# Pre-norm tanh RNN followed by SwitchHead mixture-of-experts attention, with residuals

A Trainium2 kernel in Tile, and a series of changes to it. Each change is traced through the code, then its result is given.

The sequence is cut into 128 segments of 16 steps that run side by side: TensorE multiplies by `wh`, VectorE adds `xi` and ScalarE applies tanh. Run `a` estimates the segment ends, run `b` starts from them, and a runtime `If` repeats the run when the two disagree. The attention loop then issues two score tiles per iteration T, copies them into the `ring` tiles in SBUF, keeps a running maximum on VectorE, and some `LAG` iterations later subtracts the maximum, exponentiates and multiplies by the values. The tables `before`, `first_behind` and `behind` place the expert mixing, the gates, the second batch's normalization and the output projection into chosen iterations. Semaphores and slot waits are derived from the accesses to each tile, while `manual_schedule` blocks hold the hand-written order.

## The inputs

The reference program's inputs, by name, type and shape:

~~~text
L0_attn_x: float32 [2, 2048, 256]
L0_attn_Wi: float32 [256, 256]
L0_attn_bi: float32 [256]
L0_attn_Wh: float32 [256, 256]
L0_attn_bh: float32 [256]
L0_ffn_Wq: float32 [256, 512]
L0_ffn_Wk: float32 [256, 512]
L0_ffn_Ws: float32 [256, 40]
L0_ffn_Wd: float32 [256, 40]
L0_ffn_Wv: float32 [5, 256, 64]
L0_ffn_Wo: float32 [5, 64, 256]
~~~

## The kernel

This version passes the check below.

~~~python
from contextlib import ExitStack
import concourse.bass as bass
import concourse.tile as tile
from concourse import mybir
from concourse.masks import make_identity
from concourse._compat import with_exitstack
F32 = mybir.dt.float32
I32 = mybir.dt.int32
AF = mybir.ActivationFunctionType
ALU = mybir.AluOpType
AX = mybir.AxisListType
P = 128
EPS = 1e-5
PSUM = bass.MemoryType.PSUM
@with_exitstack
def rnn_then_switchhead_kernel(
    ctx: ExitStack,
    tc: tile.TileContext,
    x: bass.AP,
    WiT: bass.AP,
    bi: bass.AP,
    WhT: bass.AP,
    bh: bass.AP,
    Wq: bass.AP,
    Wk: bass.AP,
    Ws: bass.AP,
    Wd: bass.AP,
    Wv: bass.AP,
    Wo: bass.AP,
    out: bass.AP,
):
    nc = tc.nc
    B, T, D = x.shape
    E, _, DH = Wv.shape
    H = Wq.shape[1] // DH
    KC = D // P
    NCH = T // P
    NP = H // 2
    QB = 512
    NQ = T // QB
    QS = QB // P
    ED = E * DH
    HE = H * E
    SCALE = float(DH) ** -0.5
    const = ctx.enter_context(tc.tile_pool(name="const", bufs=1))
    keep = ctx.enter_context(tc.tile_pool(name="keep", bufs=1))
    early = ctx.enter_context(tc.tile_pool(name="early", bufs=1))
    rw = ctx.enter_context(ExitStack())
    rconst = rw.enter_context(tc.tile_pool(name="rconst", bufs=1))
    xt = []
    for c in range(NCH):
        t = rconst.tile([P, B, D], F32, tag=f"x{c}", name=f"x{c}")
        xt.append(t)
    dram = ctx.enter_context(tc.tile_pool(name="dram", bufs=1, space=bass.MemoryType.DRAM))
    x1d = dram.tile([NCH, P, B, D], F32, name="x1d")
    yd = dram.tile([B, T // 512, P, 4, E, DH], F32, name="yd")
    xvd = dram.tile([B, NCH // 4, P, 4, DH, E], F32, name="xvd")
    def load_x(c):
        nc.sync.dma_start(
            out=xt[c], in_=x.rearrange("b (n s) d -> s n b d", s=NCH)[c]
        )
    load_x(0)
    wi = rconst.tile([P, KC, D], F32, name="wi")
    wh = rconst.tile([P, KC, D], F32, name="wh")
    bias = rconst.tile([P, 2, KC], F32, name="bias")
    bsum = rconst.tile([P, KC], F32, name="bsum")
    nc.scalar.dma_start(out=wi, in_=WiT.rearrange("(c p) h -> p c h", p=P))
    nc.scalar.dma_start(out=wh, in_=WhT.rearrange("(c p) h -> p c h", p=P))
    with nc.allow_non_contiguous_dma(reason="two columns of biases"):
        nc.scalar.dma_start(out=bias[:, 0, :], in_=bi.rearrange("(c p) -> p c", p=P))
        nc.scalar.dma_start(out=bias[:, 1, :], in_=bh.rearrange("(c p) -> p c", p=P))
    ident = const.tile([P, P], F32, name="ident")
    make_identity(nc, ident)
    for c in range(1, NCH):
        load_x(c)
    wsd = const.tile([P, KC, 2 * HE], F32, name="wsd")
    nc.scalar.dma_start(out=wsd[:, :, 0:HE], in_=Ws.rearrange("(c p) g -> p c g", p=P))
    nc.scalar.dma_start(out=wsd[:, :, HE:], in_=Wd.rearrange("(c p) g -> p c g", p=P))
    wq = const.tile([P, KC, H * DH], F32, name="wq")
    wk = const.tile([P, KC, H * DH], F32, name="wk")
    wv = const.tile([P, KC, E, DH], F32, name="wv")
    wo = const.tile([P, (ED + P - 1) // P, D], F32, name="wo")
    nc.sync.dma_start(out=wq, in_=Wq.rearrange("(c p) h -> p c h", p=P))
    nc.sync.dma_start(out=wk, in_=Wk.rearrange("(c p) h -> p c h", p=P))
    for kc in range(KC):
        nc.sync.dma_start(
            out=wv[:, kc], in_=Wv[:, kc * P : (kc + 1) * P, :].rearrange("e p k -> p e k")
        )
    wo_rows = Wo.rearrange("e k d -> (e k) d")
    o_chunks = [(i, min(P, ED - i)) for i in range(0, ED, P)]
    nc.vector.memset(wo[:, len(o_chunks) - 1, :], 0.0)
    for i, (r0, n) in enumerate(o_chunks):
        nc.sync.dma_start(out=wo[0:n, i, :], in_=wo_rows[r0 : r0 + n, :])
    ones32 = const.tile([P, 32], F32, name="ones32")
    nc.vector.memset(ones32, 1.0)
    ramp = const.tile([P, E], F32, name="ramp")
    for e in range(E):
        nc.vector.memset(ramp[:, e : e + 1], float(e))
    xn2T = keep.tile([P, KC, B, T], F32, name="xn2T")
    gates_all = keep.tile([P, NCH, B, 2 * HE], F32, name="gates_all")
    ps_m = ctx.enter_context(tc.tile_pool(name="ps_m", bufs=2, space=PSUM))
    def misc(shape, nm):
        return ps_m.tile(shape, F32, tag="m", name=nm)
    heads = [(b, h) for b in range(B) for h in range(H)]
    HC = NCH // 2
    k_of, q_of = {}, {}
    def keys(i, part):
        b, h = heads[i]
        if part == 0:
            k_of[i] = early.tile([P, HC, P], F32, tag="k", bufs=2, name=f"k{i}")
        pk = misc([P, HC // 2, P], f"pk{i}_{part}")
        c0 = part * HC
        xc = xn2T[:, :, b, :].rearrange("p k (c o n) -> p k c o n", o=2, n=P)
        for kc in range(KC):
            for o in range(2):
                for g in range(0, DH, 32):
                    at_col = o * DH + g
                    nc.tensor.matmul(
                        pk[at_col : at_col + 32],
                        lhsT=wk[:, kc, h * DH + g : h * DH + g + 32],
                        rhs=xc[:, kc, c0 // 2 : (c0 + HC) // 2, o, :],
                        start=kc == 0,
                        stop=kc == KC - 1,
                        tile_position=(0, at_col),
                    )
        nc.scalar.copy(k_of[i][:, c0 // 2 : (c0 + HC) // 2, :], pk)
    def queries(i, part):
        b, h = heads[i]
        pq = misc([P, QB], f"pq{i}_{part}")
        for kc in range(KC):
            for o in range(2):
                n = 2 * part + o
                for g in range(0, DH, 32):
                    at_col = o * DH + g
                    nc.tensor.matmul(
                        pq[at_col : at_col + 32, :],
                        lhsT=wq[:, kc, h * DH + g : h * DH + g + 32],
                        rhs=xn2T[:, kc, b, n * QB : (n + 1) * QB],
                        start=kc == 0,
                        stop=kc == KC - 1,
                        tile_position=(0, at_col),
                    )
        q = early.tile([P, QB], F32, tag="q", bufs=2, name=f"q{i}_{part}")
        qs = early.tile([P, QB], F32, tag="qs", bufs=2, name=f"qs{i}_{part}")
        nc.scalar.mul(q, pq, SCALE)
        nc.sync.dma_start(out=qs[0:DH, :], in_=q[DH:P, :])
        nc.sync.dma_start(out=qs[DH:P, :], in_=q[0:DH, :])
        q_of[i, 2 * part] = (q, qs)
        q_of[i, 2 * part + 1] = (qs, q)
    def stats(pool, mv, src, nm):
        st = pool.tile([P, 6], F32, tag="ln_st", name=f"st{nm}")
        nc.vector.bn_stats(st, src)
        nc.vector.bn_aggr(mv, st)
    def guess(pool, mv, n, nm):
        neg = pool.tile([P, n], F32, tag=f"ln_m{n}", name=f"m{nm}")
        nc.vector.tensor_scalar(neg, mv[:, :, 0], -1.0, None, ALU.mult)
        v = pool.tile([P, n], F32, tag=f"ln_v{n}", name=f"v{nm}")
        nc.vector.tensor_scalar(v, mv[:, :, 1], EPS, None, ALU.add)
        half = pool.tile([P, n], I32, tag=f"ln_i{n}", name=f"i{nm}")
        nc.vector.tensor_scalar(half, v.bitcast(I32), 1, None, ALU.logical_shift_right)
        y = pool.tile([P, n], I32, tag=f"ln_y{n}", name=f"y{nm}")
        nc.vector.tensor_scalar(y, half, -1.0, float(0x5F3759DF), ALU.mult, ALU.add)
        return neg, v, y.bitcast(F32)
    def newton(pool, v, y, n, steps, nm):
        for k in steps:
            a = pool.tile([P, n], F32, tag=f"ln_a{n}", name=f"a{nm}_{k}")
            nc.vector.scalar_tensor_tensor(a, y, -0.5, y, ALU.mult, ALU.mult)
            h = pool.tile([P, n], F32, tag=f"ln_h{n}", name=f"h{nm}_{k}")
            nc.vector.tensor_tensor(h, a, v, ALU.mult)
            z = pool.tile([P, n], F32, tag=f"ln_z{n}", name=f"z{nm}_{k}")
            nc.vector.scalar_tensor_tensor(z, h, 1.5, y, ALU.add, ALU.mult)
            y = z
        return y
    def scales(pool, mv, n, nm):
        neg, v, y = guess(pool, mv, n, nm)
        return neg, newton(pool, v, y, n, range(3), nm)
    def normalize(dst, src, neg, y, k, eng=nc.gpsimd):
        eng.tensor_scalar(
            dst, src, neg[:, k : k + 1], y[:, k : k + 1], ALU.add, ALU.mult
        )
    def choose(pool, b, c0, n, half, nm, logits):
        gl = gates_all[:, c0 : c0 + n, b, half * HE : (half + 1) * HE]
        g = gl.rearrange("p c (h e) -> p c h e", e=E)
        nc.scalar.copy(logits, gl)
        g0 = logits.rearrange("p c (h e) -> p c h e", e=E)
        rank = pool.tile([P, n, H, E], F32, tag="rank", bufs=1, name=f"rank{nm}")
        nc.gpsimd.tensor_copy(
            rank.rearrange("p c h e -> p (c h) e"),
            ramp.unsqueeze(1).to_broadcast([P, n * H, E]),
        )
        if not half:
            sg = pool.tile([P, n, HE], F32, tag="sg", bufs=2, name=f"sg{nm}")
            nc.scalar.activation(sg, gl, AF.Tanh, scale=0.5)
        later = []
        for d in range(1, E):
            a = pool.tile([P, n, H, E - d], F32, tag=f"later{d}", bufs=1 + (d > 1), name=f"lt{nm}_{d}")
            nc.vector.tensor_tensor(a, g0[:, :, :, d:E], g[:, :, :, 0 : E - d], ALU.is_gt)
            later.append(a)
        def count(d):
            lo, hi = rank[:, :, :, 0 : E - d], rank[:, :, :, d:E]
            nc.gpsimd.tensor_tensor(lo, lo, later[d - 1], ALU.add)
            nc.gpsimd.tensor_tensor(hi, hi, later[d - 1], ALU.subtract)
        def take():
            rank_ = rank.rearrange("p c h e -> p c (h e)")
            if half:
                nc.gpsimd.tensor_scalar(gl, rank_, 1.5, None, ALU.is_lt)
                return
            nc.gpsimd.tensor_scalar(sg, sg, 0.5, 0.5, ALU.mult, ALU.add)
            nc.gpsimd.tensor_scalar(rank_, rank_, 1.5, None, ALU.is_lt)
            nc.gpsimd.tensor_tensor(gl, rank_, sg, ALU.mult)
        return [lambda d=d: count(d) for d in range(1, E)] + [take]
    S = NCH
    NS = P
    NEWTON = 3
    rst = rw.enter_context(tc.tile_pool(name="rst", bufs=1))
    xi = rst.tile([P, KC, S, B, NS], F32, name="xi")
    hs = rst.tile([P, KC, S, B, NS], F32, name="hs")
    ends = rst.tile([P, KC, B, NS + 1], F32, name="ends")
    ones = rst.tile([P, 1], F32, name="ones")
    nc.gpsimd.memset(ends, 0.0)
    nc.gpsimd.memset(ones, 1.0)
    with tc.tile_pool(name="prep", bufs=3) as pp, tc.tile_pool(
        name="lna", bufs=3
    ) as lnp, tc.tile_pool(name="ps_xi", bufs=3, space=PSUM) as ps_xi, tc.tile_pool(
        name="ps_t", bufs=3, space=PSUM
    ) as ps_t, tc.manual_schedule():
        norm_of, turned = {}, {}
        def measure(c0, n):
            mv = pp.tile([P, n * B, 2], F32, tag=f"mv{n}", name=f"mva{c0}")
            for c in range(c0, c0 + n):
                for b in range(B):
                    stats(lnp, mv[:, (c - c0) * B + b, :], xt[c][:, b, :], f"a{c}_{b}")
            neg, y = scales(lnp, mv, n * B, f"a{c0}")
            for c in range(c0, c0 + n):
                norm_of[c] = neg, y, (c - c0) * B
        def turn_in(c):
            neg, y, k = norm_of.pop(c)
            xn = pp.tile([P, B, D], F32, tag="xn", bufs=2, name=f"xn{c}")
            tp = ps_t.tile([P, KC, B, P], F32, tag="tp", name=f"tpa{c}")
            for b in range(B):
                normalize(xn[:, b, :], xt[c][:, b, :], neg, y, k + b)
                for kc in range(KC):
                    nc.tensor.transpose(tp[:, kc, b, :], xn[:, b, kc * P : (kc + 1) * P], ident)
            turned[c] = pp.tile([P, KC, B, P], F32, tag="xnT", bufs=2, name=f"xnT{c}")
            nc.scalar.copy(turned[c], tp)
        def project_in(c):
            xnT = turned.pop(c)
            for mc in range(KC):
                px = ps_xi.tile([P, B, P], F32, tag="px", name=f"px{c}_{mc}")
                for kc in range(KC):
                    nc.tensor.matmul(
                        px.rearrange("p b n -> p (b n)"),
                        lhsT=wi[:, kc, mc * P : (mc + 1) * P],
                        rhs=xnT[:, kc].rearrange("p b n -> p (b n)"),
                        start=kc == 0,
                        stop=kc == KC - 1,
                    )
                nc.scalar.activation(xi[:, mc, c], px, AF.Identity, bias=bsum[:, mc : mc + 1])
        groups, c0 = [], 0
        for n in (1, 1, 2, 3, 4, 5):
            groups.append((c0, n))
            c0 += n
        assert c0 == NCH
        measure(*groups.pop(0))
        nc.vector.tensor_tensor(bsum, bias[:, 0, :], bias[:, 1, :], ALU.add)
        for c in range(NCH):
            while groups and groups[0][0] <= c + 2:
                measure(*groups.pop(0))
            if c == 0:
                turn_in(0)
                project_in(0)
            if c + 1 < NCH:
                turn_in(c + 1)
            if c:
                project_in(c)
    TOL = 4 * 2.0**-23
    GC = NCH // 2
    SKIP = 3
    EARLY = S - 1
    sp = rw.enter_context(tc.tile_pool(name="step", bufs=3))
    lnp = rw.enter_context(tc.tile_pool(name="ln", bufs=2))
    ps_t = ctx.enter_context(ExitStack())
    pst = ps_t.enter_context(tc.tile_pool(name="ps_tb", bufs=2, space=PSUM))
    mv2 = [sp.tile([P, GC, 2], F32, tag=f"mv{g}", bufs=1, name=f"mvb{g}") for g in range(2)]
    tp_of, root_of = {}, {}
    def step(nm, s, prev, h, ps_h):
        for b in range(B):
            if prev is None:
                for mc in range(KC):
                    nc.scalar.activation(h[:, mc, b, :], xi[:, mc, s, b, :], AF.Tanh)
                continue
            pre = sp.tile([P, KC, NS], F32, tag=f"pre{b}", name=f"pre{nm}_{s}_{b}")
            for mc in range(KC):
                ph = ps_h.tile([P, NS], F32, tag=f"ph{b}_{mc}", name=f"ph{nm}_{s}_{b}_{mc}")
                for kc in range(KC):
                    nc.tensor.matmul(
                        ph,
                        lhsT=wh[:, kc, mc * P : (mc + 1) * P],
                        rhs=prev(kc, b),
                        start=kc == 0,
                        stop=kc == KC - 1,
                    )
                nc.vector.tensor_tensor(pre[:, mc, :], ph, xi[:, mc, s, b, :], ALU.add)
                nc.scalar.activation(h[:, mc, b, :], pre[:, mc, :], AF.Tanh)
    def run(nm, from_zero, keep_states, ps_h, beside=None):
        prev = None if from_zero else (lambda kc, b: ends[:, kc, b, 0:NS])
        for s in range(SKIP if from_zero else 0, S):
            if keep_states:
                h = hs[:, :, s]
            elif s == S - 1:
                h = ends[:, :, :, 1:]
            else:
                h = sp.tile([P, KC, B, NS], F32, tag="h", name=f"h{nm}_{s}")
            step(nm, s, prev, h, ps_h)
            if beside:
                beside(s)
            prev = lambda kc, b, h=h: h[:, kc, b, :]
    def turn_back(c, nm, eng=None):
        tp = pst.tile([P, B, KC, P], F32, tag="tp", name=f"tpb{nm}{c}")
        for b in range(B):
            for kc in range(KC):
                nc.tensor.transpose(tp[:, b, kc, :], hs[:, kc, c, b, :], ident)
        tp = tp.rearrange("p b c d -> p b (c d)")
        if eng is nc.vector:
            nc.vector.tensor_tensor(xt[c], xt[c], tp, ALU.add)
        else:
            hv = sp.tile([P, B, D], F32, tag="hv", bufs=2, name=f"hv{nm}{c}")
            nc.scalar.copy(hv, tp)
            nc.gpsimd.tensor_tensor(xt[c], xt[c], hv, ALU.add)
        nc.sync.dma_start(out=x1d[c], in_=xt[c])
    def stats_back(c, nm):
        stats(lnp, mv2[c // GC][:, c % GC, :], xt[c][:, 0, :], f"b{nm}{c}")
    def roots(mv, n, nm, pool=lnp, split=False):
        ps = misc([P, 4, n], f"rt{nm}")
        m, v, z = ps[:, 0], ps[:, 1], (ps[:, 2], ps[:, 3])
        r = pool.tile([P, 6, n], F32, tag=f"root{n}", bufs=2 if pool is lnp else 1, name=f"root{nm}")
        half, a, i = r[:, 3], r[:, 4], r[:, 5].bitcast(I32)
        nc.vector.tensor_scalar(m, mv[:, :, 0], -1.0, None, ALU.mult)
        nc.vector.tensor_scalar(v, mv[:, :, 1], EPS, None, ALU.add)
        nc.vector.tensor_scalar(half, v, -0.5, None, ALU.mult)
        nc.vector.tensor_scalar(i, v.bitcast(I32), 1, None, ALU.logical_shift_right)
        y = z[0]
        nc.vector.tensor_scalar(y.bitcast(I32), i, -1.0, float(0x5F3759DF), ALU.mult, ALU.add)
        nc.vector.tensor_copy(r[:, 0], m)
        yield
        for k in range(NEWTON):
            if y is None:
                z = misc([P, 2, n], f"ru{nm}")
                y = z[:, 0]
                nc.vector.tensor_copy(y, r[:, 1])
                z = y, z[:, 1]
            nc.vector.tensor_tensor(a, half, y, ALU.mult)
            nc.vector.tensor_tensor(a, a, y, ALU.mult)
            o = z[1] if y is z[0] else z[0]
            nc.vector.scalar_tensor_tensor(o, a, 1.5, y, ALU.add, ALU.mult)
            y = o
            if split and k == 0:
                nc.vector.tensor_copy(r[:, 1], y)
                y = None
            yield
        nc.vector.tensor_copy(r[:, 1], y)
        nc.vector.tensor_tensor(r[:, 2], r[:, 0], y, ALU.mult)
        yield r[:, 0], r[:, 1], r[:, 2]
    def norm_back(c, nm, eng):
        neg, y, off = root_of[c // GC]
        xn = sp.tile([P, 2, D], F32, tag="xn2", bufs=GC // 2, name=f"xn2{nm}_{c}")
        for o in range(2):
            x1, k = xt[c + o][:, 0, :], c % GC + o
            if eng[o] is nc.scalar:
                nc.scalar.activation(
                    xn[:, o, :], x1, AF.Identity, bias=off[:, k : k + 1], scale=y[:, k : k + 1]
                )
            else:
                normalize(xn[:, o, :], x1, neg, y, k, eng[o])
        return xn
    def turn_norm(c, xn, nm):
        tp = pst.tile([P, KC, 2, P], F32, tag="tp", name=f"tpc{nm}{c}")
        for o in range(2):
            for kc in range(KC):
                nc.tensor.transpose(tp[:, kc, o, :], xn[:, o, kc * P : (kc + 1) * P], ident)
        nc.scalar.copy(
            xn2T[:, :, 0, c * P : (c + 2) * P], tp.rearrange("p k o n -> p k (o n)")
        )
    pool2 = (nc.gpsimd, nc.gpsimd)
    xn_of = {}
    def beside(s):
        if s >= 1:
            turn_back(s - 1, "b")
        if s >= 2:
            stats_back(s - 2, "b")
        if s == GC + 2:
            root_of["todo"] = roots(mv2[0], GC, "b")
            next(root_of["todo"])
            next(root_of["todo"])
        if s == GC + 3:
            next(root_of["todo"])
            next(root_of["todo"])
        if s == GC + 4:
            *_, root_of[0] = root_of["todo"]
        if s >= GC + 4:
            c = 2 * (s - GC - 4)
            xn_of[c] = norm_back(c, "b", (nc.scalar, nc.gpsimd))
    def logits(c0, nm, between=None):
        pg = misc([P, 4, 2 * HE], f"pg{nm}{c0}")
        for c in range(c0, c0 + 4):
            for kc in range(KC):
                nc.tensor.matmul(
                    pg[:, c - c0, :],
                    lhsT=xn2T[:, kc, 0, c * P : (c + 1) * P],
                    rhs=wsd[:, kc, :],
                    start=kc == 0,
                    stop=kc == KC - 1,
                )
            if between and c == c0 + 1:
                between()
        nc.scalar.copy(gates_all[:, c0 : c0 + 4, 0, :], pg)
    with tc.tile_pool(name="ps_h", bufs=1, space=PSUM) as ps_h:
        with tc.manual_schedule():
            run("a", True, False, ps_h)
            run("b", False, True, ps_h, beside)
            N = KC * B * NS
            off = sp.tile([P, KC, B, NS], F32, tag="off", bufs=1, name="off")
            nc.vector.tensor_tensor(off, hs[:, :, S - 1], ends[:, :, :, 1:], ALU.subtract)
            good = sp.tile([P, KC, B, NS], F32, tag="good", bufs=1, name="good")
            nc.vector.tensor_scalar(good, off, TOL, None, ALU.is_le)
            nc.vector.scalar_tensor_tensor(good, off, -TOL, good, ALU.is_ge, ALU.mult)
            count = sp.tile([P, 1], F32, tag="count", bufs=1, name="count")
            nc.vector.tensor_reduce(count, good.rearrange("p c b n -> p (c b n)"), AX.X, ALU.add)
            turn_norm(0, xn_of.pop(0), "b")
            turn_back(S - 1, "b", nc.vector)
            for c in range(2, GC, 2):
                turn_norm(c, xn_of.pop(c), "b")
            pc = misc([1, 1], "pc")
            logits(
                0, "b",
                lambda: nc.tensor.matmul(pc, lhsT=count, rhs=ones, start=True, stop=True),
            )
            stats_back(EARLY - 1, "b")
            again = sp.tile([1, 1], I32, tag="again", bufs=1, name="again")
            nc.vector.tensor_scalar(again, pc, float(P * N) - 0.5, None, ALU.is_lt)
        flag = nc.values_load(again[0:1, 0:1], min_val=0, max_val=1)
        with tc.If(flag > 0):
            for c in range(S):
                load_x(c)
            with tc.For_i(0, NS - 1, 1):
                nc.vector.tensor_copy(ends[:, :, :, 1:], hs[:, :, S - 1])
                run("c", False, True, ps_h)
            for c in range(S):
                turn_back(c, "c")
                if c < EARLY:
                    stats_back(c, "c")
            *_, root_of[0] = roots(mv2[0], GC, "c")
            for c in range(0, GC, 2):
                turn_norm(c, norm_back(c, "c", pool2), "c")
            logits(0, "c")
    with tc.manual_schedule():
        stats_back(S - 1, "d")
        *_, root_of[1] = roots(mv2[1], GC, "d")
        for c in range(GC, S, 2):
            xn_of[c] = norm_back(c, "d", (nc.vector, nc.gpsimd))
        queries(0, 0)
        keys(0, 0)
        logits(4, "d")
        for c in range(GC, S, 2):
            turn_norm(c, xn_of.pop(c), "d")
    ps_t.close()
    rw.close()
    U_T = NCH // 4
    LAG = U_T + 2
    RING = (LAG + 4, LAG + 3)
    big = ctx.enter_context(tc.tile_pool(name="big", bufs=1))
    ap = ctx.enter_context(tc.tile_pool(name="attn", bufs=2))
    four = ctx.enter_context(tc.tile_pool(name="four", bufs=1))
    ps_s = ctx.enter_context(tc.tile_pool(name="ps_s", bufs=2, space=PSUM))
    ps_o = ctx.enter_context(tc.tile_pool(name="ps_o", bufs=1, space=PSUM))
    units = [(i, n) for i in range(len(heads)) for n in range(NQ)]
    NT = len(units) * U_T
    v_of, xq_of, y_of = {}, {}, {}
    ring, m_of, mm_of, mx_of, top_of, o_of, den_of = {}, {}, {}, {}, {}, {}, {}
    def by_quarters(dst, b, c, w):
        for kc in range(KC):
            for g in range(0, P, 32):
                nc.tensor.matmul(
                    dst[g : g + 32],
                    lhsT=xn2T[:, kc, b, c * P + g : c * P + g + 32],
                    rhs=w[:, kc],
                    start=kc == 0,
                    stop=kc == KC - 1,
                    tile_position=(0, g),
                )
    def experts(b, c):
        pv = misc([P, E, DH], f"pv{b}_{c}")
        by_quarters(pv.rearrange("p e k -> p (e k)"), b, c, wv.rearrange("p c e k -> p c (e k)"))
        xw = ap.tile([P, DH, E], F32, tag="xw", bufs=2, name=f"xw{b}_{c}")
        nc.scalar.copy(xw, pv.rearrange("p e k -> p k e"))
        nc.sync.dma_start(out=xvd[b, c // 4, :, c % 4], in_=xw)
    def first_experts(c):
        part = c // 4
        if c % 4 == 0:
            tag = ("y", "y", "xq", "pro")[part]
            xq_of[0, part] = four.tile([P, 4, DH, E], F32, tag=tag, bufs=1 + (tag == "y"), name=f"xf{part}")
        xq = xq_of[0, part]
        pv = ps_o.tile([P, E, DH], F32, tag="d", name=f"pvf{c}") if c % 2 else misc([P, E, DH], f"pvf{c}")
        by_quarters(pv.rearrange("p e k -> p (e k)"), 0, c, wv.rearrange("p c e k -> p c (e k)"))
        nc.scalar.copy(xq[:, c % 4], pv.rearrange("p e k -> p k e"))
        if c % 4 == 3:
            nc.sync.dma_start(out=xvd[0, part], in_=xq)
    def fetch(i, part):
        xq = four.tile([P, 4, DH, E], F32, tag="xq", bufs=1, name=f"xq{i}_{part}")
        nc.sync.dma_start(out=xq, in_=xvd[heads[i][0], part])
        xq_of[i, part] = xq
    def mix(i, part):
        b, h = heads[i]
        if part == 0:
            v_of[i] = ap.tile([P, NCH, DH], F32, tag="v", name=f"v{i}")
        w = gates_all[:, 4 * part : 4 * part + 4, b, h * E : (h + 1) * E]
        wp = misc([P, 4, E], f"wp{i}_{part}")
        nc.vector.tensor_copy(wp, w)
        xq = xq_of[i, part]
        nc.vector.tensor_tensor(
            xq, xq, wp.unsqueeze(2).to_broadcast([P, 4, DH, E]), ALU.mult
        )
    def mix_sum(i, part):
        xq = xq_of.pop((i, part))
        nc.vector.tensor_reduce(v_of[i][:, 4 * part : 4 * part + 4, :], xq, AX.X, ALU.add)
    def scores(t):
        i, n = units[t // HC]
        c = t % HC
        ss = ps_s.tile([P, 2, QB], F32, tag="s", name=f"s{t}")
        for o in range(2):
            half = slice(o * DH, (o + 1) * DH)
            nc.tensor.matmul(
                ss[:, o, :],
                lhsT=k_of[i][half, c, :],
                rhs=q_of[i, n][o][half, :],
                start=True,
                stop=True,
            )
        return ss
    def stage(t, ss):
        p = ap.tile([P, 2, QB], F32, tag=f"p{t % 2}", bufs=RING[t % 2], name=f"p{t}")
        nc.scalar.copy(p, ss)
        ring[t] = p
    def largest(t, ss):
        u, c = t // HC, t % HC
        if c == 1:
            m_of[u] = ap.tile([P, 2, QB], F32, tag="mx", bufs=1, name=f"m{u}")
        m = m_of[u]
        if c != HC - 2:
            nc.vector.tensor_tensor(m, ss, ring[t - 1] if c == 1 else m, ALU.max)
            return
        half = misc([P, QB], f"mh{u}")
        nc.vector.tensor_tensor(half, ss[:, 0, :], m[:, 0, :], ALU.max)
        nc.vector.tensor_tensor(m[:, 1, :], ss[:, 1, :], m[:, 1, :], ALU.max)
        mm_of[u] = ap.tile([P, QB], F32, tag="mm", bufs=1, name=f"mm{u}")
        nc.vector.tensor_tensor(mm_of[u], half, m[:, 1, :], ALU.max)
        m_of.pop(u)
    def turn_max(u):
        pm = misc([P, QS, P], f"pm{u}")
        mm = mm_of.pop(u)
        for s in range(QS):
            nc.tensor.transpose(pm[:, s, :], mm[:, s * P : (s + 1) * P], ident)
        mx_of[u] = (pm, ap.tile([P, QS], F32, tag="mq", name=f"mq{u}"))
    def reduce_max(u):
        pm, mq = mx_of[u]
        nc.vector.tensor_reduce(mq, pm, AX.X, ALU.max)
    def spread_max(u):
        _, mq = mx_of.pop(u)
        if u == len(units) - 1:
            pt = ps_s.tile([P, 2, QB], F32, tag="s", name=f"pt{u}")[:, 0, :]
            pt = pt.rearrange("p (s q) -> p s q", q=P)
        else:
            pt = misc([P, QS, P], f"pt{u}")
        for s in range(QS):
            nc.tensor.transpose(pt[:, s, :], mq[:, s : s + 1].to_broadcast([P, P]), ident)
        pt = pt.rearrange("p s q -> p (s q)")
        top_of[u] = (pt, ap.tile([P, QB], F32, tag="top", name=f"top{u}"))
        nc.scalar.copy(top_of[u][1], pt)
    def subtract(t):
        u, c = t // HC, t % HC
        p = ring[t]
        last = u == len(units) - 1 and c % 2 == 0
        eng, top = (nc.vector, top_of[u][0]) if c < 2 or last else (nc.gpsimd, top_of[u][1])
        eng.tensor_tensor(p, p, top.unsqueeze(1).to_broadcast([P, 2, QB]), ALU.subtract)
    def exponential(t):
        nc.scalar.activation(ring[t], ring[t], AF.Exp)
    def products(t):
        u, c = t // HC, t % HC
        i, _ = units[u]
        if c == 0:
            o_of[u] = ps_o.tile([P, QB], F32, tag="o", name=f"o{u}")
        for o in range(2):
            for g in range(0, DH, 32):
                at_col = o * DH + g
                nc.tensor.matmul(
                    o_of[u][at_col : at_col + 32, :],
                    lhsT=v_of[i][:, 2 * c + o, g : g + 32],
                    rhs=ring[t][:, o, :],
                    start=c == 0,
                    stop=c == HC - 1,
                    tile_position=(0, at_col),
                )
    def fold(t):
        nc.gpsimd.dma_start(out=ring[t], in_=ring.pop(t + 1), accum_op=ALU.add)
    def sums(t, t1, first, last):
        u = t // HC
        if first:
            den_of[u] = ps_o.tile([P, QB], F32, tag="d", name=f"d{u}")
        for g in range(4):
            nc.tensor.matmul(
                den_of[u][32 * g : 32 * (g + 1), :],
                lhsT=ones32,
                rhs=ring[(t, t1)[g // 2]][:, g % 2, :],
                start=first,
                stop=last,
                tile_position=(0, 32 * g),
            )
        ring.pop(t)
        ring.pop(t1)
    def take(u):
        o = o_of.pop(u)
        os = ap.tile([P, QB], F32, tag="os", bufs=1, name=f"os{u}")
        nc.scalar.copy(os[0:DH, :], o[0:DH, :])
        nc.vector.tensor_tensor(os[0:DH, :], o[DH:P, :], os[0:DH, :], ALU.add)
        o_of["s", u] = os
    def take_sums(u):
        d, os = den_of.pop(u), o_of["s", u]
        nc.scalar.copy(os[DH:P, :], d[DH:P, :])
        nc.vector.tensor_tensor(os[DH:P, :], d[0:DH, :], os[DH:P, :], ALU.add)
    def weigh(u):
        i, n = units[u]
        b, h = heads[i]
        os = o_of.pop(("s", u))
        po = misc([P, QS, P], f"po{u}")
        for s in range(QS):
            nc.tensor.transpose(po[:, s, :], os[:, s * P : (s + 1) * P], ident)
        den = ap.tile([P, QS], F32, tag="den", name=f"den{u}")
        nc.vector.tensor_reduce(
            den, po.rearrange("p s (g r) -> p s g r", r=32)[:, :, 2:4, 0], AX.X, ALU.add
        )
        rec = po[:, :, DH + 1 : DH + 2]
        nc.vector.reciprocal(rec, den.unsqueeze(2))
        mask = gates_all[:, n * QS : (n + 1) * QS, b, HE + h * E : HE + (h + 1) * E]
        mr = ap.tile([P, QS, E], F32, tag="mr", name=f"mr{u}")
        nc.vector.tensor_tensor(mr, rec.to_broadcast([P, QS, E]), mask, ALU.mult)
        return po, mr
    def masked(dst, po, mr, s, n):
        nc.vector.tensor_tensor(
            dst,
            po[:, s : s + n, 0:DH].unsqueeze(2).to_broadcast([P, n, E, DH]),
            mr[:, s : s + n].unsqueeze(3).to_broadcast([P, n, E, DH]),
            ALU.mult,
        )
    def close(u):
        i, n = units[u]
        b, h = heads[i]
        po, mr = weigh(u)
        pr = four.tile([P, QS, E, DH], F32, tag="pro", bufs=1, name=f"pro{u}")
        masked(pr, po, mr, 0, QS)
        o_of["p", u] = pr
    def fetch_y(u):
        i, n = units[u]
        b, _ = heads[i]
        y_of[b, n] = four.tile([P, QS, E, DH], F32, tag="y", bufs=2, name=f"y{b}_{n}")
        nc.sync.dma_start(out=y_of[b, n], in_=yd[b, n])
    def close_last(u):
        i, n = units[u]
        b, _ = heads[i]
        po, mr = weigh(u)
        y = y_of[b, n]
        pr = four.tile([P, QS, E, DH], F32, tag="pro", bufs=1, name=f"pro{u}")
        for s in range(QS):
            masked(pr[:, s : s + 1], po, mr, s, 1)
            nc.vector.tensor_tensor(y[:, s], y[:, s], pr[:, s], ALU.add)
    def gather(u):
        i, n = units[u]
        b, h = heads[i]
        pr = o_of.pop(("p", u))
        if h == 0:
            nc.sync.dma_start(out=yd[b, n], in_=pr)
        elif h < H - 1:
            nc.gpsimd.dma_start(out=yd[b, n], in_=pr, accum_op=ALU.add)
        else:
            y = y_of[b, n]
            nc.gpsimd.tensor_tensor(y, y, pr, ALU.add)
    yT_of = {"n": 0}
    yT_all = [big.tile([P, len(o_chunks), P], F32, name=f"yT{k}") for k in range(2)]
    for yT in yT_all:
        nc.gpsimd.memset(yT[:, len(o_chunks) - 1, :], 0.0)
    def turn_out(b, c):
        yf = y_of[b, c // QS][:, c % QS].rearrange("p e k -> p (e k)")
        py = misc([P, len(o_chunks), P], f"py{b}_{c}")
        for k, (r0, m) in enumerate(o_chunks):
            nc.tensor.transpose(py[0:m, k, :], yf[:, r0 : r0 + m], ident)
        yT = yT_all[yT_of["n"] % 2]
        yT_of["n"] += 1
        full = sum(m == P for _, m in o_chunks)
        nc.scalar.copy(yT[:, 0:full, :], py[:, 0:full, :])
        for k, (r0, m) in enumerate(o_chunks):
            if m < P:
                nc.scalar.copy(yT[0:m, k, :], py[0:m, k, :])
        z = ap.tile([P, D], F32, tag="z", name=f"z{b}_{c}")
        nc.sync.dma_start(out=z, in_=x1d[c, :, b, :])
        yT_of[b, c] = (yT, z)
    def project_out(b, c):
        yT, z = yT_of.pop((b, c))
        pz = misc([P, D], f"pz{b}_{c}")
        for k, (r0, m) in enumerate(o_chunks):
            for g in range(0, P, 32):
                nc.tensor.matmul(
                    pz[g : g + 32],
                    lhsT=yT[:, k, g : g + 32],
                    rhs=wo[:, k, :],
                    start=k == 0,
                    stop=k == len(o_chunks) - 1,
                    tile_position=(0, g),
                )
        nc.vector.tensor_tensor(z, pz, z, ALU.add)
        nc.sync.dma_start(out=out[b].rearrange("(n s) d -> s n d", s=NCH)[c], in_=z)
    late = {}
    def load_late(b, c):
        late["x", c] = ap.tile([P, D], F32, tag="xl", name=f"xl{b}_{c}_{len(late)}")
        nc.sync.dma_start(out=late["x", c], in_=x1d[c, :, b, :])
    def stats_late(b, c):
        if c == 0:
            late["mv"] = ap.tile([P, NCH, 2], F32, tag="mvl", bufs=1, name=f"mvl{b}")
        stats(ap, late["mv"][:, c, :], late["x", c], f"l{b}_{c}")
    def scales_late(b, part):
        if part == 0:
            late["r"] = roots(late["mv"], NCH, f"l{b}", ap, True)
            next(late["r"])
            next(late["r"])
        else:
            *_, late["s"] = late["r"]
    def normalize_late(b, c):
        normalize(late["x", c], late["x", c], *late["s"][:2], c)
    def turn_late(b, c):
        tp = misc([P, KC, P], f"tpl{b}_{c}")
        for kc in range(KC):
            nc.tensor.transpose(tp[:, kc, :], late["x", c][:, kc * P : (kc + 1) * P], ident)
        nc.scalar.copy(xn2T[:, :, b, c * P : (c + 1) * P], tp)
    def logits_late(b, c):
        pg = misc([P, 2 * HE], f"pgl{b}_{c}")
        by_quarters(pg, b, c, wsd)
        nc.scalar.copy(gates_all[:, c, b, :], pg)
    def logits_first(c0):
        pg = misc([P, 4, 2 * HE], f"pgf{c0}")
        for c in range(c0, c0 + 4):
            for kc in range(KC):
                nc.tensor.matmul(
                    pg[:, c - c0, :],
                    lhsT=xn2T[:, kc, 0, c * P : (c + 1) * P],
                    rhs=wsd[:, kc, :],
                    start=kc == 0,
                    stop=kc == KC - 1,
                )
        nc.scalar.copy(gates_all[:, c0 : c0 + 4, 0, :], pg)
    def gates(b, part, half, at_once):
        logits = misc([P, HC, HE], f"lg{b}_{part}_{half}")
        todo = choose(ap, b, part * HC, HC, half, f"{b}_{part}_{half}", logits)
        for f in todo if at_once else ():
            f()
        late["c"] = [] if at_once else todo
    def gates_go_on():
        late["c"].pop(0)()
    before, first_behind, behind = {}, {}, {}
    def at(table, T, f, *a):
        table.setdefault(T, []).append(lambda: f(*a))
    H_T = NQ * U_T
    for part in range(2):
        at(behind, part, logits_first, HC + 4 * part)
    for part in range(2):
        at(behind, 1 + part, gates, 0, part, 0, True)
        at(behind, 4 + 6 * part, gates, 0, part, 1, False)
        for k in range(E):
            at(behind, 5 + 6 * part + k, gates_go_on)
    for i, (b, h) in enumerate(heads):
        T0 = i * H_T
        if i == 0:
            at(before, 0, keys, 0, 1)
            for c in range(NCH):
                at(behind, (c + 2) // 3, first_experts, c)
        else:
            at(before, T0 - 2 * U_T + 2, keys, i, 0)
            at(before, T0 - 2 * U_T + 3, queries, i, 0)
            at(before, T0 - U_T + 2, keys, i, 1)
        at(before, T0 + 2, queries, i, 1)
        for part in range(4):
            if i == 0:
                at(behind, (3, 5, 6, 7)[part], mix, i, part)
                at(behind, (3, 5, 6, 7)[part], mix_sum, i, part)
            else:
                T = max(T0 + U_T * (part - 3) + 2, LAG + 2)
                at(behind, T - 1, fetch, i, part)
                at(behind, T, mix, i, part)
                at(before, T + 1, mix_sum, i, part)
        if h == H - 3 and b + 1 < B:
            for c in range(NCH):
                T = T0 + c // 2 * U_T + 1
                at(before if c % 2 else behind, T + c % 2, experts, b + 1, c)
    for b in range(1, B):
        T0 = (b - 1) * H * H_T + 2 * LAG + 3
        for c in range(NCH):
            T = T0 + c // 2 * U_T
            at(behind, T - 2 + c % 2, load_late, b, c)
            at(behind, T, stats_late, b, c)
        T0 += NCH // 2 * U_T
        for part in range(2):
            at(behind, T0 + 3, scales_late, b, part)
            T0 += U_T
        for c in range(NCH):
            T = T0 + c // 2 * U_T + c % 2
            at(behind, T - 2, load_late, b, c)
            at(behind, T, normalize_late, b, c)
            at(behind, T + 2, turn_late, b, c)
            at(behind if c % 2 else before, T + 3, logits_late, b, c)
        T0 += 2 * NCH + U_T
        for part in range(2):
            for half in range(2):
                at(behind, T0, gates, b, part, half, False)
                for k in range(E):
                    at(behind, T0 + 1 + k, gates_go_on)
                T0 += 2 * U_T
        assert T0 <= b * H * H_T
    for u, (i, n) in enumerate(units):
        b, h = heads[i]
        T1 = (u + 1) * U_T
        at(first_behind, T1, spread_max, u)
        outs = [(b, n * QS + s) for s in range(QS)]
        if u == len(units) - 1:
            outs = [(b, c) for c in range(n * QS - QS, n * QS + QS)]
            todo = [(turn_out, *outs[0])]
            for k, o in enumerate(outs):
                todo += [(turn_out, *x) for x in outs[k + 1 : k + 2]] + [(project_out, *o)]
            at(behind, T1 + LAG - 1, fetch_y, u)
            for x in todo[:3] + [(take_sums, u), (close_last, u)] + todo[3:]:
                at(behind, T1 + LAG, *x)
            continue
        at(behind, T1 + LAG + 1, take_sums, u)
        at(behind, T1 + LAG + 2, close, u)
        at(behind, T1 + LAG + 3, gather, u)
        if h == H - 1:
            at(behind, T1 + LAG, fetch_y, u)
            if u < len(units) - 2:
                T = T1 + LAG + 4
                for o, t, p in zip(outs, (0, 1, 3, 3), (1, 2, 3, 4)):
                    at(before if o[1] % QS == 2 else behind, T + t, turn_out, *o)
                    at(behind if o[1] % QS == 2 else before, T + p, project_out, *o)
    with tc.manual_schedule():
        for T in range(NT + LAG + 1):
            new = (2 * T, 2 * T + 1) if T < NT else ()
            sub = [t for t in (2 * (T - LAG + 1), 2 * (T - LAG + 1) + 1) if 0 <= t < 2 * NT]
            old = [t for t in (2 * (T - LAG), 2 * (T - LAG) + 1) if 0 <= t < 2 * NT]
            u_old = (T - LAG) // U_T - 1
            done = (T - LAG) % U_T == 0 and 0 <= u_old < len(units)
            fresh = sub and sub[0] % HC == 0
            if done:
                take(u_old)
            if old:
                exponential(old[1])
            ss = [scores(t) for t in new]
            if new:
                stage(new[0], ss[0])
            if T % U_T == 0:
                if new:
                    stage(new[1], ss[1])
                if 0 < T <= NT:
                    turn_max(T // U_T - 1)
                    reduce_max(T // U_T - 1)
                if new:
                    largest(new[1], ss[1])
            elif new:
                largest(new[1], ss[1])
                stage(new[1], ss[1])
            if fresh:
                subtract(sub[0])
            if T % U_T and new:
                largest(new[0], ss[0])
            if fresh:
                subtract(sub[1])
            if sub and not fresh:
                subtract(sub[0])
            k = T - LAG
            if 0 < k < NT - U_T + 1:
                fold(2 * (k - 1))
            if sub and not fresh:
                subtract(sub[1])
            for f in before.pop(T, []):
                f()
            for t in old:
                products(t)
            if 3 <= k and k % 2 and k - 3 < NT - U_T:
                t = 2 * (k - 3)
                sums(t, t + 2, t % HC == 0, t % HC != 0)
            if NT - 2 <= k < NT:
                t0 = 2 * (NT - U_T)
                for t in range(t0, t0 + 4, 2) if k == NT - 2 else ():
                    sums(t, t + 1, t == t0, False)
                sums(2 * k, 2 * k + 1, False, k == NT - 1)
            if sub:
                exponential(sub[0])
            for f in first_behind.pop(T, []) + behind.pop(T, []):
                f()
        assert not before and not behind and not first_behind
def kernel(
    L0_attn_x,
    L0_attn_Wi,
    L0_attn_bi,
    L0_attn_Wh,
    L0_attn_bh,
    L0_ffn_Wq,
    L0_ffn_Wk,
    L0_ffn_Ws,
    L0_ffn_Wd,
    L0_ffn_Wv,
    L0_ffn_Wo,
):
    import numpy as np
    import concourse.bacc as bacc
    from concourse.bass_utils import run_bass_kernel_spmd
    ins = {
        "x": L0_attn_x,
        "WiT": np.asarray(L0_attn_Wi).T,
        "bi": L0_attn_bi,
        "WhT": np.asarray(L0_attn_Wh).T,
        "bh": L0_attn_bh,
        "Wq": L0_ffn_Wq,
        "Wk": L0_ffn_Wk,
        "Ws": L0_ffn_Ws,
        "Wd": L0_ffn_Wd,
        "Wv": L0_ffn_Wv,
        "Wo": L0_ffn_Wo,
    }
    nc = bacc.Bacc("TRN2", target_bir_lowering=False, num_devices=1)
    arrays, args = {}, []
    for name, a in ins.items():
        a = np.ascontiguousarray(a)
        arrays[f"in_{name}"] = a
        args.append(
            nc.dram_tensor(f"in_{name}", a.shape, mybir.dt.from_np(a.dtype), kind="ExternalInput").ap()
        )
    o = nc.dram_tensor("out_0", tuple(L0_attn_x.shape), F32, kind="ExternalOutput").ap()
    with tile.TileContext(nc) as tc:
        rnn_then_switchhead_kernel(tc, *args, o)
    r = run_bass_kernel_spmd(nc, [arrays], core_ids=[0])
    return r.results[0]["out_0"]
~~~

## The check

Each version is built for the chip and then run in the instruction-level simulator with its race detector on. The run must end, and the outputs must be finite and agree with the reference within bounds. A version can fail by a data race (a PSUM bank conflict among them), a semaphore race, a deadlock, NaN or inf, wrong values, a read of memory that it has not written, or a refusal by the build. The simulator fills memory that was never written with NaN and refuses most reads of bytes that still belong to an earlier tile. Tile gives a tile its slot at its first write; tiles of one tag take their slots in the order in which the code first writes them, while other ready work may be reordered; a deadlock over slots is found when the kernel is built.

## Change 1, to the kernel above

~~~diff
--- before.py
+++ after.py
@@ -883,8 +883,11 @@
             k = T - LAG
             if 0 < k < NT - U_T + 1:
                 fold(2 * (k - 1))
-            if sub and not fresh:
+            if sub and not fresh and T < NT + LAG - 2:
                 subtract(sub[1])
+            if T == NT + LAG - 3:
+                subtract(sub[0] + 2)
+                subtract(sub[1] + 2)
             for f in before.pop(T, []):
                 f()
             for t in old:
@@ -897,8 +900,13 @@
                 for t in range(t0, t0 + 4, 2) if k == NT - 2 else ():
                     sums(t, t + 1, t == t0, False)
                 sums(2 * k, 2 * k + 1, False, k == NT - 1)
-            if sub:
+            if sub and T < NT + LAG - 2:
                 exponential(sub[0])
+            if NT < T < NT + LAG - 2:
+                exponential(sub[1])
+            if T == NT + LAG - 3:
+                exponential(sub[0] + 2)
+                exponential(sub[1] + 2)
             for f in first_behind.pop(T, []) + behind.pop(T, []):
                 f()
         assert not before and not behind and not first_behind
~~~

Near the end of the attention loop, the change issues the subtraction and exponential for the final pair of score tiles earlier and adds earlier exponentials for `sub[1]`. Two things are to be checked: whether every tile in `ring` passes through `exponential` exactly once before `products` reads it, and whether `subtract` is applied exactly once to each tile of the final pair.

`exponential` works in place: `nc.scalar.activation(ring[t], ring[t], AF.Exp)`. With NCH = 16, `U_T` is 4 and `LAG` is 6, and `old[1]` of iteration T+1 is `sub[1]` of iteration T. The added lines exponentiate tiles 2NT-7, 2NT-5 and 2NT-3 at T = NT+1, NT+2 and NT+3, and tile 2NT-1 as `sub[1] + 2` at NT+3. The line `if old:` with `exponential(old[1])` is untouched, so at NT+2 to NT+5 it runs on the same four tiles again, ahead of `products`. The exponential of a value in (0, 1] lies between 1 and e, so the odd tiles of the last unit carry nearly flat weights.

For the final pair, both subtractions are issued at NT+3. At NT+4 `sub` is that pair again. The guard stops `subtract(sub[1])`, but `subtract(sub[0])` still stands under `if sub and not fresh:`. Tile 2NT-2 therefore loses the maximum a second time, after its exponential.

The double exponential comes first, at NT+2. Both faults spoil the last unit's query rows in the last batch.

Verdict: it gives wrong values.

Result: the version gave wrong values.

~~~text
output 0 (2, 2048, 256): relative error 9.160e-02 (under 2e-2 is asked for); farthest at (1, 1565, 104): -0.48829126358032227 for 2.5378317832946777
~~~

## Change 2, to the kernel above

~~~diff
--- before.py
+++ after.py
@@ -193,7 +193,7 @@
             nc.scalar.activation(sg, gl, AF.Tanh, scale=0.5)
         later = []
         for d in range(1, E):
-            a = pool.tile([P, n, H, E - d], F32, tag=f"later{d}", bufs=1 + (d > 1), name=f"lt{nm}_{d}")
+            a = pool.tile([P, n, H, E - d], F32, tag=f"later{d}", bufs=1 + (1 < d < 4), name=f"lt{nm}_{d}")
             nc.vector.tensor_tensor(a, g0[:, :, :, d:E], g[:, :, :, 0 : E - d], ALU.is_gt)
             later.append(a)
         def count(d):
@@ -663,7 +663,7 @@
         b, _ = heads[i]
         y_of[b, n] = four.tile([P, QS, E, DH], F32, tag="y", bufs=2, name=f"y{b}_{n}")
         nc.sync.dma_start(out=y_of[b, n], in_=yd[b, n])
-    def close_last(u):
+    def close_last(u, outs):
         i, n = units[u]
         b, _ = heads[i]
         po, mr = weigh(u)
@@ -672,6 +672,11 @@
         for s in range(QS):
             masked(pr[:, s : s + 1], po, mr, s, 1)
             nc.vector.tensor_tensor(y[:, s], y[:, s], pr[:, s], ALU.add)
+        for s in range(QS):
+            turn_out(*outs[s], True)
+            if s:
+                project_out(*outs[s - 1])
+        project_out(*outs[-1])
     def gather(u):
         i, n = units[u]
         b, h = heads[i]
@@ -687,9 +692,13 @@
     yT_all = [big.tile([P, len(o_chunks), P], F32, name=f"yT{k}") for k in range(2)]
     for yT in yT_all:
         nc.gpsimd.memset(yT[:, len(o_chunks) - 1, :], 0.0)
-    def turn_out(b, c):
+    def turn_out(b, c, spare=False):
         yf = y_of[b, c // QS][:, c % QS].rearrange("p e k -> p (e k)")
-        py = misc([P, len(o_chunks), P], f"py{b}_{c}")
+        if spare:
+            py = ps_s.tile([P, 2, QB], F32, tag="s", name=f"py{b}_{c}")[:, 0, : len(o_chunks) * P]
+            py = py.rearrange("p (k n) -> p k n", n=P)
+        else:
+            py = misc([P, len(o_chunks), P], f"py{b}_{c}")
         for k, (r0, m) in enumerate(o_chunks):
             nc.tensor.transpose(py[0:m, k, :], yf[:, r0 : r0 + m], ident)
         yT = yT_all[yT_of["n"] % 2]
@@ -699,7 +708,7 @@
         for k, (r0, m) in enumerate(o_chunks):
             if m < P:
                 nc.scalar.copy(yT[0:m, k, :], py[0:m, k, :])
-        z = ap.tile([P, D], F32, tag="z", name=f"z{b}_{c}")
+        z = ap.tile([P, D], F32, tag="z", bufs=3, name=f"z{b}_{c}")
         nc.sync.dma_start(out=z, in_=x1d[c, :, b, :])
         yT_of[b, c] = (yT, z)
     def project_out(b, c):
@@ -828,24 +837,33 @@
         at(first_behind, T1, spread_max, u)
         outs = [(b, n * QS + s) for s in range(QS)]
         if u == len(units) - 1:
-            outs = [(b, c) for c in range(n * QS - QS, n * QS + QS)]
-            todo = [(turn_out, *outs[0])]
-            for k, o in enumerate(outs):
-                todo += [(turn_out, *x) for x in outs[k + 1 : k + 2]] + [(project_out, *o)]
-            at(behind, T1 + LAG - 1, fetch_y, u)
-            for x in todo[:3] + [(take_sums, u), (close_last, u)] + todo[3:]:
-                at(behind, T1 + LAG, *x)
+            at(behind, T1 + LAG - 2, fetch_y, u)
+            at(behind, T1 + LAG, take_sums, u)
             continue
         at(behind, T1 + LAG + 1, take_sums, u)
+        if h == H - 1:
+            at(behind, T1 + LAG, fetch_y, u)
+        if u == len(units) - 2:
+            at(behind, T1 + LAG + 1, close, u)
+            at(behind, T1 + LAG + 1, gather, u)
+            continue
         at(behind, T1 + LAG + 2, close, u)
+        if u == len(units) - 3:
+            at(behind, T1 + LAG + 2, gather, u)
+            continue
         at(behind, T1 + LAG + 3, gather, u)
         if h == H - 1:
-            at(behind, T1 + LAG, fetch_y, u)
-            if u < len(units) - 2:
-                T = T1 + LAG + 4
-                for o, t, p in zip(outs, (0, 1, 3, 3), (1, 2, 3, 4)):
-                    at(before if o[1] % QS == 2 else behind, T + t, turn_out, *o)
-                    at(behind if o[1] % QS == 2 else before, T + p, project_out, *o)
+            T = T1 + LAG + 4
+            for o, t, p in zip(outs, (0, 1, 3, 3), (1, 2, 3, 4)):
+                at(before if o[1] % QS == 2 else behind, T + t, turn_out, *o)
+                at(behind if o[1] % QS == 2 else before, T + p, project_out, *o)
+    last = [(B - 1, c) for c in range(NCH - 3 * QS, NCH)]
+    for k in range(0, 2 * QS, 2):
+        T = NT + 2 + k // 2
+        for o in last[k : k + 2]:
+            at(behind, T, turn_out, *o, o[1] % 2 == 0)
+            at(behind if T == NT + LAG - 1 else before, T + 1, project_out, *o)
+    at(behind, NT + LAG, close_last, len(units) - 1, last[2 * QS :])
     with tc.manual_schedule():
         for T in range(NT + LAG + 1):
             new = (2 * T, 2 * T + 1) if T < NT else ()
@@ -856,7 +874,7 @@
             fresh = sub and sub[0] % HC == 0
             if done:
                 take(u_old)
-            if old:
+            if old and T < NT + 2:
                 exponential(old[1])
             ss = [scores(t) for t in new]
             if new:
@@ -878,13 +896,16 @@
                 largest(new[0], ss[0])
             if fresh:
                 subtract(sub[1])
-            if sub and not fresh:
+            if sub and not fresh and T < NT + LAG - 2:
                 subtract(sub[0])
             k = T - LAG
             if 0 < k < NT - U_T + 1:
                 fold(2 * (k - 1))
-            if sub and not fresh:
+            if sub and not fresh and T < NT + LAG - 2:
                 subtract(sub[1])
+            if T == NT + LAG - 3:
+                subtract(sub[0] + 2)
+                subtract(sub[1] + 2)
             for f in before.pop(T, []):
                 f()
             for t in old:
@@ -897,8 +918,13 @@
                 for t in range(t0, t0 + 4, 2) if k == NT - 2 else ():
                     sums(t, t + 1, t == t0, False)
                 sums(2 * k, 2 * k + 1, False, k == NT - 1)
-            if sub:
+            if sub and T < NT + LAG - 2:
                 exponential(sub[0])
+            if NT < T < NT + LAG - 2:
+                exponential(sub[1])
+            if T == NT + LAG - 3:
+                exponential(sub[0] + 2)
+                exponential(sub[1] + 2)
             for f in first_behind.pop(T, []) + behind.pop(T, []):
                 f()
         assert not before and not behind and not first_behind
~~~

The change reschedules the final subtractions, exponentials and output chunks, moves some transposes into `ps_s`, and alters the slot counts of `z` and `later{d}`. Two things are to be checked: whether every tile in `ring` gets one `subtract` and one `exponential` before `products`, and whether each `py` tile under tag `s` takes a slot only after `subtract` has finished reading `pt{u}` there.

The last unit owns tiles 2NT-8 to 2NT-1, and `LAG` is 6. `exponential(old[1])` now stops after T = NT+1, where it takes 2NT-9. At NT+1 to NT+3, `sub[0]` and `sub[1]` are subtracted and exponentiated, which covers 2NT-8 to 2NT-3. At NT+3 the `+ 2` lines do the same for 2NT-2 and 2NT-1. At NT+4 the guards `T < NT + LAG - 2` stop both subtractions and the exponential, and at NT+5 `sub` is empty. Each tile gets one of each, and `products` reads the final pair at NT+5.

Tag `s` has two slots, and `spread_max` writes `pt` into one at NT. Its last reader is the Vector `subtract` of 2NT-2, issued at NT+3 before `behind` runs. Chunk 4's `py`, at NT+2, takes the slot which the score tiles left. Chunk 6's `py` is issued in `behind` at NT+3, after every reader of `pt` and after chunk 4's copies. A slot's release covers all its accessors, and these are all traced earlier, so the waits point backwards only. The last three units still call `fetch_y` before `gather` or `close_last`, and these before `turn_out` of their chunks; the `y` tile fetched at NT+4 follows the last reader of the one two units earlier, at NT+3.

Verdict: it passes the check.

Result: the version passed the check.

## Change 3, on top of change 2

~~~diff
--- before.py
+++ after.py
@@ -708,7 +708,7 @@
         for k, (r0, m) in enumerate(o_chunks):
             if m < P:
                 nc.scalar.copy(yT[0:m, k, :], py[0:m, k, :])
-        z = ap.tile([P, D], F32, tag="z", bufs=3, name=f"z{b}_{c}")
+        z = ap.tile([P, D], F32, tag="z", name=f"z{b}_{c}")
         nc.sync.dma_start(out=z, in_=x1d[c, :, b, :])
         yT_of[b, c] = (yT, z)
     def project_out(b, c):
~~~

The change removes `bufs=3` from the `z` tile in `turn_out`, so the tag uses the default two slots of pool `ap`. Two things are to be checked: whether `turn_out` and `project_out` are ordered so that at most two `z` tiles are ever needed at once, and whether each `x1d` load into `z` follows the store to `out` that reads that slot.

`turn_out` first writes `z` by the load from `x1d`; `project_out` adds `pz` into it and stores it. In the version it starts from, chunks 4 and 5 are turned in `behind` at NT+2 and both projected in `before` at NT+3, ahead of chunks 6 and 7. The same holds up to chunks 10 and 11, whose `project_out` calls were put into `behind` at NT+6 ahead of `close_last`. That function turns 12 and 13, projects 12, turns 14, projects 13, turns 15, then projects 14 and 15. No more than two `z` tiles lie between the two calls, and earlier units hold one at a time.

Chunk 12 reuses the slot of 10, and 14 that of 12; in each case the store is issued on `nc.sync` before the load. The Trainium skill ("DMA: Bandwidth & Descriptors") says that only a completion semaphore orders two DMAs. The slot's release supplies that wait, because it depends on every accessor, the store included. The awaited store stands ahead of the load in the queue, so the load is held but no circle of waits arises.

Verdict: it passes the check.

Result: the version passed the check.

## Change 4, to the kernel above

~~~diff
--- before.py
+++ after.py
@@ -193,7 +193,7 @@
             nc.scalar.activation(sg, gl, AF.Tanh, scale=0.5)
         later = []
         for d in range(1, E):
-            a = pool.tile([P, n, H, E - d], F32, tag=f"later{d}", bufs=1 + (d > 1), name=f"lt{nm}_{d}")
+            a = pool.tile([P, n, H, E - d], F32, tag=f"later{d}", bufs=1 + (1 < d < 4), name=f"lt{nm}_{d}")
             nc.vector.tensor_tensor(a, g0[:, :, :, d:E], g[:, :, :, 0 : E - d], ALU.is_gt)
             later.append(a)
         def count(d):
~~~

The change reduces the `later{d}` tiles with `d` of four or more from two slots to one. Two things are to be checked: whether `gates_go_on` issues every pending `count` before the next `choose` writes a `later{d}` tile of the same tag, and whether the Vector write into the reused slot waits for the GpSimd reads in `count` without a cycle of waits.

`choose` writes `later1`, `later2` and so on with Vector, and returns the `count` calls followed by `take`. In the first batch's half 0, `gates` has `at_once` true, so all of them are issued inside the call, at T = 1 and again at T = 2. For half 1 the calls of `gates` stand at T = 4 and T = 10, and `gates_go_on` pops one entry per iteration from T = 5 and T = 11. `count(4)` is the fourth pop, at T = 8, ahead of T = 10. For later batches `gates` stands at T0, `count(4)` at T0+4 and the next `gates` at T0+8. Every reader of `later4` is issued before the next tile of that tag.

With one slot, the next Vector `is_gt` into `later4` waits for the two GpSimd instructions of `count(4)`, since a release depends on all accessors. Those wait for the previous `later4` write, for `rank`, for earlier counts and for what stands ahead of them in the GpSimd queue, all traced before the new `choose`. Up to those counts, GpSimd needs nothing from the waiting Vector instruction or from what follows it, so the waits close no circle.

Verdict: it passes the check.

Result: the version passed the check.
